# A change to a kernel

A Trainium2 kernel in raw Bass. Each change is traced through the code before it is run; then its result is given, and at the end why.

## The inputs

The reference program's inputs, by name, type and shape:

~~~text
x: float32 [16, 256, 256]
ctx_1024: float32 [16, 256, 256]
L0_attn_W_in: float32 [1024, 256]
L0_attn_b_in: float32 [1024]
L0_attn_conv_w: float32 [512, 1, 4]
L0_attn_conv_b: float32 [512]
L0_attn_W_ssm: float32 [32, 512]
L0_attn_b_ssm: float32 [32]
L0_attn_A: float32 [32, 32]
L0_attn_Bv: float32 [32]
L0_attn_Cv: float32 [32]
L0_attn_Dv: float32 [512]
L0_attn_W_out: float32 [256, 512]
L0_attn_b_out: float32 [256]
L0_xattn_Wq: float32 [256, 256]
L0_xattn_bq: float32 [256]
L0_xattn_Wk: float32 [256, 256]
L0_xattn_bk: float32 [256]
L0_xattn_Wv: float32 [256, 256]
L0_xattn_bv: float32 [256]
L0_xattn_Wo: float32 [256, 256]
L0_xattn_bo: float32 [256]
L0_ffn_Wr: float32 [256, 8]
L0_ffn_W1: float32 [8, 256, 1024]
L0_ffn_W2: float32 [8, 1024, 256]
~~~

## The kernel

This version passes the check below. Parts that the changes do not touch are left out, as marked.

~~~python
from contextlib import ExitStack
import concourse.bass as bass
from concourse import mybir
F32 = mybir.dt.float32
F32R = mybir.dt.float32r
BF16 = mybir.dt.bfloat16
I32 = mybir.dt.int32
U32 = mybir.dt.uint32
ALU = mybir.AluOpType
ACT = mybir.ActivationFunctionType
AX = mybir.AxisListType
P = 128
B, S, D = 16, 256, 256
H, NS, K = 512, 32, 4
NH, HD = 16, 16
E, CAP, F = 8, 640, 1024
NT = B * S
KD = D // P
# ... lines 19 to 26 left out
FAR = float(1 << 20)
ROW = D + 2
def need(eng, sem, value):
    if isinstance(value, int) and value <= 0:
        return
    eng.wait_ge(sem, value)
class Steps:
    def __init__(self, eng, sem, per_turn, turn):
        self.eng, self.sem, self.per_turn, self.turn, self.n = eng, sem, per_turn, turn, 0
    def done(self, instruction):
# ... lines 37 to 41 left out
def mixer_in(nc, T, PS, sem, c, dram):
    gated, s_all = c["gated"], c["s"]
# ... lines 44 to 51 left out
    conv = T("conv", [P, 2, G, S], F32)
    xh = T("xh", [P, 2, MH, GT], F32)
    sgate = T("sgate", [P, MH, GT], F32)
    u = T("u", [P, Q4, NC, B], F32)
    a_rep = T("a_rep", [NS, 2, P], F32)
    a_tr = T("a_tr", [NS, 2, NS], F32)
    b_col = T("b_col", [P, 1], F32)
    pw = T("pw", [P, L, NS], F32)
    cw = T("cw", [P, S], F32)
    gw = T("gw", [P, L], F32)
    w_end = T("w_end", [P, Q4, 4, NS], F32)
# ... lines 63 to 68 stand in the diff
    ps_pow = PS("ps_pow", [P, 512], F32)
    ps_end = PS("ps_end", [P, 512], F32)
    ps_s = PS("ps_s", [P, 512], F32)
    w_here, x_here, a_here = sem("w_here"), [sem("x_even"), sem("x_odd")], sem("a_here")
    xh_mm, gate_mm, u_mm = sem("xh_mm"), sem("gate_mm"), sem("u_mm")
    pad_ready, conv_ready, xh_ready = sem("pad_ready"), sem("conv_ready"), sem("xh_ready")
    gate_ready, gated_done, u_ready = sem("gate_ready"), sem("gated_done"), sem("u_ready")
    pads_zero, conv_step = sem("pads_zero"), sem("conv_step")
    pow_mm, pow_copied, tables, zeroed = sem("pow_mm"), sem("pow_copied"), sem("tables"), sem("zeroed")
    end_mm, ends_ready, s_mm, s_ready = sem("end_mm"), sem("ends_ready"), sem("s_mm"), sem("s_ready")
    LEVELS = 8
    n_loads = 6
    with nc.Block() as block:
        @block.sync
        def _(sp):
# ... lines 84 to 95 left out
            sp.dma_start(w_ssm[:], dram["w_ssm"].rearrange("(k p) n -> p k n", p=P)).then_inc(w_here, 16)
            sp.dma_start(bias_ssm[:], dram["b_ssm"]).then_inc(w_here, 16)
            def load_x(g, buf):
                sp.wait_ge(gate_mm, MH)
                sp.wait_ge(gate_mm, g * MH - MH)
                sp.dma_start(xt[:, buf], dram["x_t"][:, bass.ds(g * GT, GT)].rearrange("(k p) t -> p k t", p=P)
                             ).then_inc(x_here[buf], 16)
            with sp.Fori(1, NG // 2) as gg:
                load_x(gg * 2, 0)
                load_x(gg * 2 + 1, 1)
            for tile, source in c["loads"]:
# ... lines 107 to 117 stand in the diff
                    pool.wait_ge(gate_ready, MH * g + m + 1)
                    nc.gpsimd.tensor_tensor(gated[:, m, bass.ds(g * GT, GT)], xh[:, last, m, :], sgate[:, m, :],
                                            ALU.mult).then_inc(gated_done, 1)
            with pool.Fori(0, NG // 2) as gg:
                for half in range(2):
                    gate_group(gg * 2 + half, half)
        @block.tensor
        def _(pe):
            pe.wait_ge(a_here, 80)
            for level in range(LEVELS):
                n = 1 << level
# ... lines 129 to 131 left out
                pe.matmul(ps_pow[:, 0:n], a_rep[:, cur, :], cw[0:NS, 0:n], start=True, stop=True,
                          skip_group_check=True)
                if mats:
                    pe.matmul(ps_end[:, 0:n * NS], a_rep[:, cur, :],
                              pw[0:NS, 0:n, :].rearrange("p k n -> p (k n)"), start=True, stop=True,
                              skip_group_check=True)
                pe.matmul(ps_s[0:NS, 0:P], a_tr[:, cur, :], a_rep[:, cur, :], start=True, stop=True,
                          skip_group_check=True)
                pe.matmul(ps_s[0:NS, P:P + NS], a_rep[:, cur, 0:NS], a_tr[:, cur, :], start=True, stop=True,
                          skip_group_check=True).then_inc(pow_mm, 1)
# ... lines 142 to 178 left out
            for c4 in range(4):
                for q in range(Q4):
                    pe.matmul(ps_s[NS * c4:NS * (c4 + 1), 0:4 * B], w_loc[:, q, :], uc[:, q, c4],
                              start=(q == 0), stop=False, skip_group_check=True)
            pe.wait_ge(ends_ready, 1)
            for lag in range(4):
                mm = pe.matmul(ps_s[:, lag * B:4 * B], w_lag[:, lag].rearrange("p c n -> p (c n)"),
                               ends[:, 0:4 - lag, :].rearrange("p c b -> p (c b)"),
                               start=False, stop=(lag == 3), skip_group_check=True)
            mm.then_inc(s_mm, 1)
        @block.scalar
        def _(act):
            act.wait_ge(w_here, 16 * n_loads)
            act.wait_ge(pads_zero, 1)
            def silus(g, buf):
# ... lines 194 to 207 left out
                if not isinstance(g, int) or g >= 1:
# ... lines 209 to 215 left out
            def inject_out(g):
                act.wait_ge(u_mm, g + 1)
                src = ps_u[:].rearrange("p (b c q r) -> p r q c b", b=G, c=NC, q=Q4)
                for r in range(4):
                    rows = slice(NS * r, NS * (r + 1))
                    op = nc.scalar.activation(u[rows, :, :, bass.ds(g * G, G)], src[rows, r], ACT.Identity,
                                              bias=bias_ssm[rows, :])
# ... lines 223 to 230 left out
        def _(dve):
# ... lines 232 to 234 left out
            for level in range(LEVELS):
# ... lines 236 to 238 left out
                if n < S:
                    hi = min(2 * n, S)
                    last = nc.vector.tensor_copy(cw[:, n:hi], ps_pow[:, 0:hi - n])
# ... lines 242 to 251 left out
            for r in range(4):
                rows = slice(NS * r, NS * (r + 1))
                for q in range(Q4):
                    i = 4 * q + r
                    nc.vector.tensor_scalar(w_end[rows, q], pw[rows, L - 1 - i:L - i, :].to_broadcast([NS, 4, NS]),
                                            b_col[rows, 0:1], None, ALU.mult)
                    nc.vector.tensor_copy(w_loc[rows, q, i:L], gw[rows, 0:L - i])
                lags = w_lag[rows].rearrange("p a b n -> p (a b) n")
                last = nc.vector.tensor_copy(lags[:, r + 1:, 0:L],
                                             cw[rows, 1:1 + L * (L - 1 - r)].rearrange("p (l i) -> p l i", i=L))
            last.then_inc(tables, 1)
            def convolve(g):
                for m in range(MH):
# ... lines 265 to 269 left out
                    st.done(nc.vector.tensor_scalar(conv[:, b], xpad[:, b, :, 0:S], taps[:, m, 0:1],
                                                    bias_cv[:, m:m + 1], ALU.mult, ALU.add))
                    for k in range(1, K):
                        op = nc.vector.scalar_tensor_tensor(conv[:, b], xpad[:, b, :, k:k + S], taps[:, m, k:k + 1],
                                                            conv[:, b], ALU.mult, ALU.add)
                        if k < K - 1:
                            st.done(op)
# ... lines 277 to 282 left out
            for c4 in range(4):
                rows = slice(NS * c4, NS * (c4 + 1))
                last = nc.vector.tensor_copy(ends[rows], ps_end[rows, 0:NC * B].rearrange(
                    "p (cq c4 b) -> p c4 cq b", c4=4, b=B)[:, c4])
            last.then_inc(ends_ready, 1)
            dve.wait_ge(s_mm, 1)
            nc.vector.tensor_copy(s_all[:], ps_s[:, 0:4 * B].rearrange("p (c b) -> p c b", b=B)).then_inc(s_ready, 1)
            dve.wait_ge(s_ready, 1)
            dve.wait_ge(gated_done, MH * NG)
def attend(nc, T, PS, sem, c, dram):
    gated, s_all = c["gated"], c["s"]
    w, eye, ones, mask = c["w"], c["eye"], c["ones"], c["mask"]
    KT = S // P
    MR = 96
# ... lines 297 to 302 stand in the diff
    diag = T("diag", [P, 4, 64], F32)
    y = T("y", [P, MH, S], F32)
# ... lines 305 to 323 stand in the diff
    st3, mv3, ve3 = T("st3", [P, KT, 6], F32), T("mv3", [P, KT, 2], F32), T("ve3", [P, KT], F32)
    power = T("power", [P, KT], F32)
    lg, top, where = T("lg", [P, KT, E], F32), T("top", [P, KT, 8], F32), T("where", [P, KT, 8], U32)
    ntop, den, expert = T("ntop", [P, KT], F32), T("den", [P, KT], F32), T("expert", [P, KT], F32)
    el = T("el", [P, KT, E], F32)
    hot, carry = T("hot", [P, KT, E], BF16), T("carry", [P, E], BF16)
    tri, ones_b = T("tri", [P, P], BF16), T("ones_b", [P, P], BF16)
    sel, place = T("sel", [P, KT, E], F32), T("place", [P, KT], F32)
    over, slot0, slot = T("over", [P, KT], F32), T("slot0", [P, KT], F32), T("slot", [P, KT], F32)
    dest = T("dest", [P, 2, KT], I32)
# ... lines 334 to 336 left out
    ps_o = PS("ps_o", [P, 4, S], F32)
    ps_d = PS("ps_d", [P, 512], F32)
    ps_e = PS("ps_e", [P, 512], F32)
    hscr = c["hscr"]
    names = """setup_pool setup_dve setup_pe vo_row x_in0 x_in1 ctx_in0 ctx_in1 x_added
        sbc_mm k_mm v_mm wout_mm x1t_mm q_mm mt_mm diag_done y_done k_out q_out k_hi q_hi k_split q_split v_out r1_done var1_ready
        rstd1 x1_done x1_kept x1t_out m_out k_stored q_stored k_in00 k_in01 k_in10 k_in11 q_in00 q_in01 q_in10 q_in11
        m_in max_mm max_done att_mm exp_done pv_mm oraw_lo oraw_hi ot_mm on_done ont_mm ont_out oproj_mm r2_done
        var2_ready rstd2 x2_done x2t_mm x2t_out logit_mm lg_out top_out ntop_out sel_out place_out over_out den_done hot_ready cum_mm carry_ready
        var3_ready rstd3 dest_ready place_done pay_ready sent0 sent1 out_ready out_sent0 out_sent1
        d_step o_step r_step p_step stats1 stats2 stats3""".split()
# ... lines 348 to 361 left out
    def on(n, lag):
        return not isinstance(n, int) or 0 <= n - lag < B
    def use(j, per, parity):
        if isinstance(j, int):
# ... lines 366 to 369 left out
    def behind(n, h, slots):
        return (n - 2, h - slots, 2) if h >= slots else (n - 3, h - slots + NH, 3)
    with nc.Block() as block:
        @block.sync
        def _(sp):
# ... lines 375 to 385 left out
            def stack(j, p, lo):
                need(sp, s["att_mm"], (j - 2) * NH + HH * (lo + 1))
                heads = slice(HH * lo, HH * (lo + 1))
                for rows, src in ((slice(0, 32), slice(0, 32)), (slice(32, 48), slice(16, 32)),
                                  (slice(48, 64), slice(0, 16))):
                    sp.dma_start(kst[rows, p, heads, :].bitcast(F32), hscr[p, 0, lo][src]).then_inc(k_in[p][lo], 16)
                for rows in (slice(0, 32), slice(32, 64)):
                    sp.dma_start(qst[rows, p, heads, :].bitcast(F32), hscr[p, 1, lo]).then_inc(q_in[p][lo], 16)
            def store(j, p, which, split, stored):
                sp.wait_ge(split, j + 1)
                for m in range(KD):
                    sp.dma_start(hscr[p, which, m].rearrange("(c d) h t -> (d h) c t", c=2),
                                 half[:, :, m, :].bitcast(F32)).then_inc(stored, 16)
# ... lines 399 to 426 left out
            sp.wait_ge(s["y_done"], B)
            sp.dma_start(c["w1_raw"], dram["w1"][0:D, :].rearrange("(k p) f -> p k f", p=P)).then_inc(c["w1_in"], 16)
            sp.dma_start(c["w2_raw"], dram["w2"][0:F, :].rearrange("(k p) d -> p k d", p=P)).then_inc(c["w2_in"], 16)
# ... lines 430 to 432 left out
        def _(pool):
            nc.gpsimd.memset(power[:], -0.5).then_inc(s["setup_pool"], 1)
            pool.wait_ge(s["setup_pool"], 1)
            nc.gpsimd.memset(kst[64:P, :, :, :].bitcast(F32), 1.0).then_inc(s["setup_pool"], 1)
            pool.wait_ge(s["setup_pool"], 2)
            pool.wait_ge(c["rows_blank"], 16)
            def residual(j, p):
                pool.wait_ge(x_in[p], use(j, 16, p))
                own = Steps(pool, s["p_step"], 1, j)
                need(pool, s["r1_done"], j)
                own.done(nc.gpsimd.tensor_tensor(c["x2b"][:], xres[:],
                                                c["b_out"][:, None, :].to_broadcast([P, KT, D]), ALU.add))
# ... lines 445 to 451 stand in the diff
                if on(n, 0):
                    pool.wait_ge(s["var1_ready"], n + 1)
                    nc.gpsimd.tensor_tensor(ve1[:], ve1[:], power[:], ALU.pow).then_inc(s["rstd1"], 1)
                if on(n, 0):
                    pool.wait_ge(s["x1_done"], n + 1)
                    if isinstance(n, int) and n == 0:
                        pool.wait_ge(s["vo_row"], 1)
                    nc.gpsimd.tensor_tensor(gated[:, 0:KT, bass.ds(n * S, S)], x1[:],
                                            c["b_o"][:, None, :].to_broadcast([P, KT, D]), ALU.add
                                            ).then_inc(s["x1_kept"], 1)
                    split_lo(n, s["k_hi"], s["k_split"])
                if on(n, 4):
# ... lines 464 to 468 left out
                    for t in range(KT):
                        op = nc.gpsimd.tensor_scalar(c["twice"][:, p, t, :], pay[:, p, t, 0:D], mv3[:, t, 0:1],
                                                     ve3[:, t:t + 1], ALU.subtract, ALU.mult)
# ... lines 472 to 474 left out
                if on(n, 4):
# ... lines 476 to 478 left out
                    for t in range(KT):
                        nc.gpsimd.indirect_dma_start(
                            out=dram["rows"], out_offset=bass.IndirectOffsetOnAxis(ap=dest[:, p, t:t + 1], axis=0),
                            in_=pay[:, p, t, :], in_offset=None, bounds_check=E * CAP - 1, oob_is_err=False,
# ... lines 483 to 493 left out
        def _(pe):
# ... lines 495 to 506 left out
            def keys(j, p, m):
# ... lines 508 to 510 left out
                for k in range(KD):
                    mm = pe.matmul(ps_d[:, m * S:(m + 1) * S], w["k"][:, k, m * P:(m + 1) * P], ctx[:, p, k, :],
                                   start=(k == 0), stop=(k == KD - 1), skip_group_check=True)
                if m == KD - 1:
                    mm.then_inc(s["k_mm"], 1)
            def values(j, p, t, dense):
                if t == 0 and dense is not None:
                    pe.wait_ge(s["q_out"], dense + 1)
                for k in range(KD):
                    mm = pe.matmul(ps_d[:, t * D:(t + 1) * D], ctx[:, p, k, t * P:(t + 1) * P], w["v"][:, k, :],
                                   start=(k == 0), stop=(k == KD - 1), skip_group_check=True)
                if t == KT - 1:
                    mm.then_inc(s["v_mm"], 1)
            def mixer_out(j, t):
                if t == 0:
                    pe.wait_ge(s["y_done"], j + 1)
                for m in range(MH):
                    mm = pe.matmul(ps_d[:, t * D:(t + 1) * D], y[:, m, t * P:(t + 1) * P], w["out"][:, m, :],
                                   start=(m == 0), stop=(m == MH - 1), skip_group_check=True)
                if t == KT - 1:
                    mm.then_inc(s["wout_mm"], 1)
            def turn(ps, src, done):
# ... lines 533 to 535 left out
                mm.then_inc(done, 1)
            def queries(j, m):
                if m == 0:
                    pe.wait_ge(s["x1t_out"], j + 1)
                for k in range(KD):
                    mm = pe.matmul(ps_d[:, m * S:(m + 1) * S], w["q"][:, k, m * P:(m + 1) * P], x1t[:, k, :],
                                   start=(k == 0), stop=(k == KD - 1), skip_group_check=True)
                if m == KD - 1:
                    mm.then_inc(s["q_mm"], 1)
            def maxima_rows(j, p):
                pe.wait_ge(s["max_done"], NH * j + NH)
                for t in range(KT):
                    mm = pe.transpose(ps_m[0:NH, p, 0, t * P:(t + 1) * P], nmax[:, p, t, :], eye[:])
                mm.then_inc(s["mt_mm"], 1)
            def scores(j, p, h):
                if h % HH == 0:
                    pe.wait_ge(q_in[p][h // HH], use(j, QIN, p))
                    pe.wait_ge(k_in[p][h // HH], use(j, KIN, p))
                if h == 2:
                    need(pe, s["m_out"], j)
                else:
                    need(pe, s["max_done"], NH * j + (h if h == 1 else h - 1))
                for t in range(KT):
                    mm = pe.matmul(ps_m[:, (h + (h > 0) + p) % 2, t, :], qst[0:MR, p, h, t * P:(t + 1) * P],
                                   kst[0:MR, p, h, :], start=True, stop=True, skip_group_check=True)
                mm.then_inc(s["max_mm"], 1)
            def scores_t(j, p, h):
                if h == 0:
                    pe.wait_ge(s["m_in"], j * 16 + 16)
                need(pe, s["exp_done"], NH * j + h - 1)
                for t in range(KT):
# ... lines 567 to 583 stand in the diff
                    pe.wait_ge(s["oraw_hi"], j + 1)
                    need(pe, s["place_done"], j)
                else:
                    pe.wait_ge(s["on_done"], 2 * j + 1)
                for g in range(4):
                    mm = pe.transpose(ps_e[:, g * P:(g + 1) * P], oraw[:, g, t * P:(t + 1) * P], eye[:])
                mm.then_inc(s["ot_mm"], 1)
            def project_out(j, t):
                if t == 0:
                    pe.wait_ge(s["ont_out"], j + 1)
                for k in range(KD):
                    mm = pe.matmul(ps_e[:, t * D:(t + 1) * D], ont[:, k, t * P:(t + 1) * P], w["o"][:, k, :],
                                   start=(k == 0), stop=(k == KD - 1), skip_group_check=True)
                if t == KT - 1:
                    mm.then_inc(s["oproj_mm"], 1)
            def router(j):
                pe.wait_ge(s["x2t_out"], j + 1)
                for t in range(KT):
                    for k in range(KD):
                        mm = pe.matmul(ps_e[:, t * E:(t + 1) * E], x2t[:, k, t * P:(t + 1) * P], w["r"][:, k, :],
                                       start=(k == 0), stop=(k == KD - 1), skip_group_check=True)
                mm.then_inc(s["logit_mm"], 1)
            def count(j):
                pe.wait_ge(s["hot_ready"], j + 1)
                need(pe, s["carry_ready"], j)
                for t in range(KT):
                    here = ps_e[:, t * E:(t + 1) * E]
                    pe.matmul(here, tri[:], hot[:, t, :], start=True, stop=False, skip_group_check=True)
                    if t:
                        pe.matmul(here, ones_b[:], hot[:, 0, :], start=False, stop=False, skip_group_check=True)
                    mm = pe.matmul(here, ones_b[:], carry[:], start=False, stop=True, skip_group_check=True)
                mm.then_inc(s["cum_mm"], 1)
            def step(n, p):
                q = 1 - p
                for h in range(NH):
# ... lines 619 to 622 left out
                    j, head, lag = behind(n, h, AL)
                    if on(n, lag):
                        scores_t(j, p if lag == 2 else q, head)
# ... lines 626 to 641 left out
                        count(n - 4)
                    if h in (7, 9) and on(n, 3):
                        sums_by_query(n - 3, (h - 7) // 2)
                    if h == 11 and on(n, 3):
                        pe.wait_ge(s["on_done"], 2 * (n - 3) + 2)
                        turn(ps_e, onrm, s["ont_mm"])
                    if h in (12, 13) and on(n, 3):
                        project_out(n - 3, h - 12)
                    if h == 1 and on(n, 4):
                        pe.wait_ge(s["x2_done"], n - 3)
                        turn(ps_e, pay[:, p], s["x2t_mm"])
# ... lines 653 to 660 stand in the diff
            act.wait_ge(c["loaded"], 16 * len(c["loads"]))
            def add_bias(bias, out):
                for m in range(KD):
                    op = nc.scalar.activation(kq[:, m, :], ps_d[:, m * S:(m + 1) * S], ACT.Identity,
                                              bias=bias[:, m:m + 1])
                op.then_inc(out, 1)
# ... lines 667 to 675 stand in the diff
                               ).then_inc(done, 1)
            def step(n, p):
                q = 1 - p
                for h in range(NH):
                    if h == 1 and on(n, 2):
                        act.wait_ge(s["mt_mm"], n - 1)
                        need(act, s["m_in"], 16 * (n - 2))
                        nc.scalar.copy(mrow[:], ps_m[0:NH, p, 0, :]).then_inc(s["m_out"], 1)
                    if h == 4 and on(n, 0):
                        split_hi(n, s["k_out"], s["k_hi"], s["q_stored"], 32 * n)
# ... lines 686 to 699 left out
                    if h == 6 and on(n, 0):
                        act.wait_ge(s["x1t_mm"], n + 1)
                        nc.scalar.copy(x1t[:].rearrange("p k t -> p (k t)"), ps_d[:]).then_inc(s["x1t_out"], 1)
                    if h == WL and on(n, 3):
                        sums_out(n - 3, 1, s["oraw_hi"])
                    if h == 8 and on(n, 0):
                        act.wait_ge(s["q_mm"], n + 1)
                        act.wait_ge(s["k_split"], n + 1)
                        if isinstance(n, int) and n == 0:
                            act.wait_ge(s["setup_dve"], 7)
# ... lines 710 to 731 stand in the diff
        @block.vector
        def _(dve):
            nc.vector.memset(vals[:, :, :, :, HD:VW], 1.0).then_inc(s["setup_dve"], 1)
            nc.vector.memset(carry[:], 0.0).then_inc(s["setup_dve"], 1)
            nc.vector.memset(qst[64:P, :, :, :].bitcast(F32), 0.0).then_inc(s["setup_dve"], 1)
            dve.wait_ge(c["loaded"], 16 * len(c["loads"]))
            nc.vector.tensor_scalar(w["q"][:], w["q"][:], SCALE, None, ALU.mult).then_inc(s["setup_dve"], 1)
            nc.vector.tensor_scalar(bq[:], c["b_q"][:], SCALE, None, ALU.mult).then_inc(s["setup_dve"], 1)
            nc.vector.tensor_copy(tri[:], c["tri"][:]).then_inc(s["setup_dve"], 1)
            nc.vector.tensor_copy(ones_b[:], ones[:]).then_inc(s["setup_dve"], 1)
# ... lines 742 to 746 left out
            def stats(st, src, stats_done):
                for t in range(KT):
                    op = nc.vector.bn_stats(st[:, t, :], src[:, t, 0:D])
                op.then_inc(stats_done, 1)
            def mean_var(chain, st, mv, stats_done, batch):
# ... lines 752 to 755 left out
                chain.done(op)
            def step(n, p):
# ... lines 758 to 762 left out
                for h in range(NH):
                    if on(n, 1):
                        dve.wait_ge(s["max_mm"], NH * (n - 1) + h + 1)
                        nc.vector.tensor_reduce(nmax[:, q, :, h], ps_m[:, (h + (h > 0) + q) % 2], AX.X, ALU.max,
                                                negate=True).then_inc(s["max_done"], 1)
                    if h == 0 and on(n, 0):
                        dve.wait_ge(s["wout_mm"], n + 1)
                        dve.wait_ge(s["x_added"], n + 1)
                        nc.vector.tensor_tensor(r1[:].rearrange("p t d -> p (t d)"), ps_d[:],
                                                c["x2b"][:].rearrange("p t d -> p (t d)"), ALU.add
                                                ).then_inc(s["r1_done"], 1)
                    if h == 0 and on(n, 4):
                        dve.wait_ge(s["rstd2"], i + 1)
# ... lines 776 to 782 stand in the diff
                    if h == 0 and on(n, 0):
                        dve.wait_ge(s["r1_done"], n + 1)
                        stats(st1, r1, s["stats1"])
                    if h == 1 and on(n, 0):
                        mean_var(dc, st1, mv1, s["stats1"], n)
                        nc.vector.tensor_scalar(ve1[:], mv1[:, :, 1], EPS, None, ALU.add).then_inc(s["var1_ready"], 1)
                    if h == 2 and on(n, 4):
                        dve.wait_ge(s["x2_done"], i + 1)
                        need(dve, s["out_ready"], i)
                        stats(st3, pay[:, p], s["stats3"])
                    if h == 3 and on(n, 0):
                        dve.wait_ge(s["rstd1"], n + 1)
                        need(dve, s["x1_kept"], n)
                        for t in range(KT):
                            op = nc.vector.tensor_scalar(x1[:, t, :], r1[:, t, :], mv1[:, t, 0:1], ve1[:, t:t + 1],
                                                         ALU.subtract, ALU.mult)
# ... lines 799 to 803 left out
                    if h == 3 and on(n, 4):
                        dve.wait_ge(s["logit_mm"], i + 1)
                        nc.vector.tensor_copy(lg[:].rearrange("p t e -> p (t e)"), ps_e[:, 0:KT * E]).then_inc(s["lg_out"], 1)
# ... lines 807 to 811 left out
                    if h == 4 and on(n, 4):
# ... lines 813 to 816 left out
                        rc.done(op)
                        rc.done(nc.vector.tensor_copy(expert[:], where[:, :, 0]))
# ... lines 819 to 821 left out
                        rc.done(nc.vector.tensor_scalar(slot0[:], expert[:], float(CAP), -1.0, ALU.mult, ALU.add))
                    if h == 6 and on(n, 4):
                        dve.wait_ge(s["cum_mm"], n - 3)
                        nc.vector.tensor_tensor(sel[:].rearrange("p t e -> p (t e)"), ps_e[:, 0:KT * E],
# ... lines 826 to 832 left out
                    if h == 8 and on(n, 4):
                        dve.wait_ge(s["place_out"], n - 3)
                        nc.vector.tensor_scalar(over[:], place[:], float(CAP), FAR, ALU.is_gt, ALU.mult)
                        nc.vector.tensor_tensor(slot[:], slot0[:], place[:], ALU.add).then_inc(s["over_out"], 1)
                        dve.wait_ge(s["den_done"], n - 3)
                        nc.vector.reciprocal(pay[:, p, :, D + 1], den[:]).then_inc(s["pay_ready"], 1)
# ... lines 839 to 841 left out
                    if h in (8, 10) and on(n, 3):
                        t = (h - 8) // 2
                        dve.wait_ge(s["ot_mm"], 2 * j + t + 1)
                        if t == 0:
                            need(dve, s["ont_mm"], j)
                        o4 = ps_e[:].rearrange("p (h w) -> p h w", w=VW)
                        oc.done(nc.vector.reciprocal(rec[:], o4[:, :, HD]))
                        nc.vector.tensor_tensor(onrm[:, t].rearrange("p (h d) -> p h d", d=HD), o4[:, :, 0:HD],
                                                rec[:, :, None].to_broadcast([P, NH, HD]), ALU.mult
                                                ).then_inc(s["on_done"], 1)
# ... lines 852 to 861 stand in the diff
                    if h == 11 and on(n, -1):
                        need(dve, s["sbc_mm"], n + 1)
                        nc.vector.tensor_tensor(diag[:], s_all[:, :, bass.ds(n + 1, 1)].to_broadcast([P, 4, 64]),
                                                mask[:, None, :].to_broadcast([P, 4, 64]), ALU.mult
                                                ).then_inc(s["diag_done"], 1)
                    if h == 13 and on(n, -1):
                        dve.wait_ge(s["sbc_mm"], n + 2)
                        for m in range(MH):
                            op = nc.vector.scalar_tensor_tensor(y[:, m, :], ps_d[:, 0:S], c["d_col"][:, m:m + 1],
                                                                gated[:, m, bass.ds((n + 1) * S, S)], ALU.add, ALU.mult)
                        op.then_inc(s["y_done"], 1)
            run(dve, step)
            dve.wait_ge(s["carry_ready"], B)
def experts(nc, T, PS, sem, c, dram):
    eye = c["eye"]
    TS = CAP // P
    FT = F // P
    HC = CAP // 2
    HI, LO = 0, 1
    PARTS = ((HI, HI), (HI, LO), (LO, HI))
    gated = c["gated"]
# ... lines 883 to 889 stand in the diff
    hid = T("hid", [P, 2, FT, CAP], F32R)
    st, mv, ve = T("st4", [P, TS, 6], F32), T("mv4", [P, TS, 2], F32), T("ve4", [P, TS], F32)
    power = T("power4", [P, TS], F32)
    token = T("token", [P, 2, TS], I32)
    ps_t = PS("ps_t", [P, 2, 512], F32)
    ps_h = PS("ps_h", [P, 2, 2, 512], F32)
    ps_y = PS("ps_y", [P, 2, 512], F32)
    names = """rows_in0 rows_in1 turn_mm turn_hi turn_lo hid_mm hid_hi hid_lo w1_hi w1_lo w2_hi w2_lo out_mm res_done
        var_ready rstd new_done sent0 sent1 step3 token_done setup3 stats_done""".split()
    s = {n: sem("e_" + n) for n in names}
    rows_in, sent = ([s[n + str(i)] for i in range(2)] for n in ("rows_in", "sent"))
    w1_in, w2_in = c["w1_in"], c["w2_in"]
    TURNS = (TS + 1) // 2
    def use(e, per, parity):
        if isinstance(e, int):
            return (e // 2 + 1) * per
        return e * (per // 2) + (per if parity == 0 else per // 2)
    def run(eng, step):
        step(0, 0)
        step(1, 1)
        with eng.Fori(1, E // 2 - 1) as i:
            step(i * 2, 0)
            step(i * 2 + 1, 1)
        step(E - 2, 0)
        step(E - 1, 1, last=True)
    def flat(x):
        return x.rearrange("p a b -> p (a b)")
    with nc.Block() as block:
        @block.sync
        def _(sp):
            def step(e, p, last=False):
                first = isinstance(e, int) and e == 0
                if not first:
                    sp.wait_ge(s["setup3"], 1)
                    sp.wait_ge(s["w1_lo"], e)
                    sp.dma_start(w1_raw, dram["w1"][bass.ds(e * D, D), :].rearrange("(k p) f -> p k f", p=P)
# ... lines 926 to 928 left out
                    sp.dma_start(w2_raw, dram["w2"][bass.ds(e * F, F), :].rearrange("(k p) d -> p k d", p=P)
                                 ).then_inc(w2_in, 16)
                    sp.wait_ge(s["setup3"], 1)
                need(sp, s["res_done"], (e - 1) * TS)
                need(sp, s["token_done"], e - 1)
                sp.dma_start(rows[:, p], dram["rows"][bass.ds(e * CAP, CAP), :].rearrange("(t p) r -> p t r", p=P)
# ... lines 935 to 937 left out
        def _(pe):
            def turn_rows(e, p):
                pe.wait_ge(rows_in[p], use(e, 16, p))
                for i in range(TURNS):
                    need(pe, s["turn_lo"], e * TURNS + i - 1)
                    for t in range(2 * i, min(2 * i + 2, TS)):
                        for k in range(KD):
                            mm = pe.transpose(ps_t[:, (p * TURNS + i) % 2, (t % 2) * D + k * P:(t % 2) * D + (k + 1) * P],
                                              rows[:, p, t, k * P:(k + 1) * P], eye[:])
# ... lines 947 to 959 left out
            def down(e, p):
                pe.wait_ge(s["w2_lo"], e + 1)
                pe.wait_ge(s["hid_lo"], (e + 1) * FT)
                for t in range(TS):
                    need(pe, s["res_done"], e * TS + t - 1)
# ... lines 965 to 976 left out
        def turned(e, p, i):
            n = min(2, TS - 2 * i)
            src = ps_t[:, (p * TURNS + i) % 2, 0:n * D].rearrange("p (t k c) -> p t k c", t=n, k=KD)
            return src, [xt[:, part, p, :, 2 * i * P:(2 * i + n) * P].rearrange("p k (t c) -> p t k c", t=n)
                         for part in range(2)]
        @block.scalar
        def _(act):
            def x_hi(e, p):
                for i in range(TURNS):
# ... lines 986 to 988 left out
                    nc.scalar.copy(dst[HI], src).then_inc(s["turn_hi"], 1)
            def w1_hi(e, p):
                act.wait_ge(w1_in, 16 * e + 16)
                need(act, s["hid_mm"], (e - 1) * FT)
                nc.scalar.copy(flat(w1[HI][:, p]), flat(w1_raw)).then_inc(s["w1_hi"], 1)
            def w2_hi(e, p):
                act.wait_ge(w2_in, 16 * e + 16)
                need(act, s["out_mm"], (e - 1) * TS)
                nc.scalar.copy(flat(w2[HI][:, p]), flat(w2_raw)).then_inc(s["w2_hi"], 1)
# ... lines 998 to 1000 left out
            def step(e, p, last=False):
                for f in range(FT):
                    act.wait_ge(s["hid_mm"], e * FT + f + 1)
                    need(act, s["out_mm"], e * TS)
# ... lines 1005 to 1012 left out
        def _(dve):
            def x_lo(e, p):
                for i in range(TURNS):
                    dve.wait_ge(s["turn_hi"], e * TURNS + i + 1)
                    src, dst = turned(e, p, i)
                    nc.vector.tensor_tensor(dst[LO], src, dst[HI].bitcast(F32), ALU.subtract).then_inc(s["turn_lo"], 1)
            def w1_lo(e, p):
                dve.wait_ge(s["w1_hi"], e + 1)
                nc.vector.tensor_tensor(flat(w1[LO][:, p]), flat(w1_raw), flat(w1[HI][:, p]).bitcast(F32),
                                        ALU.subtract).then_inc(s["w1_lo"], 1)
            def mean_var(e, p):
# ... lines 1024 to 1026 left out
                for t in range(TS):
                    op = nc.vector.bn_aggr(mv[:, t, :], st[:, t, :])
                chain.done(op)
                need(dve, sent[p], use(e, 16 * TS, p) - 16 * TS)
                nc.vector.tensor_copy(token[:, p, :], rows[:, p, :, D]).then_inc(s["token_done"], 1)
                nc.vector.tensor_scalar(ve[:], mv[:, :, 1], EPS, None, ALU.add).then_inc(s["var_ready"], 1)
            def norm(e, p, t):
                if t == 0:
                    dve.wait_ge(s["rstd"], e + 1)
                op = nc.vector.tensor_scalar(new[:, p, t, :], res[:, t, :], mv[:, t, 0:1], ve[:, t:t + 1],
                                             ALU.subtract, ALU.mult)
                if t == TS - 1:
# ... lines 1039 to 1041 left out
            def step(e, p, last=False):
                before = not isinstance(e, int) or e > 0
                for f in range(FT):
                    dve.wait_ge(s["hid_hi"], e * FT + f + 1)
                    nc.vector.scalar_tensor_tensor(
                        hid[:, LO, f, :].rearrange("p (c n) -> p c n", c=2), ps_h[:, f % 2, :, 0:HC], 0.0,
                        hid[:, HI, f, :].rearrange("p (c n) -> p c n", c=2).bitcast(F32), ALU.max, ALU.subtract
                    ).then_inc(s["hid_lo"], 1)
                    if f == 0 and before:
                        mean_var(e - 1, 1 - p)
                    if 1 < f < 2 + TS and before:
# ... lines 1053 to 1055 left out
                for t in range(TS):
                    dve.wait_ge(s["out_mm"], e * TS + t + 1)
                    nc.vector.scalar_tensor_tensor(res[:, t, :], ps_y[:, (p + t) % 2, 0:D], rows[:, p, t, D + 1:D + 2],
                                                   rows[:, p, t, 0:D], ALU.mult, ALU.add).then_inc(s["res_done"], 1)
                    dve.wait_ge(s["res_done"], e * TS + t + 1)
                    op = nc.vector.bn_stats(st[:, t, :], res[:, t, :])
                    if t == TS - 1:
# ... lines 1063 to 1066 left out
            mean_var(E - 1, 1)
            for t in range(TS):
                norm(E - 1, 1, t)
        @block.gpsimd
        def _(pool):
            nc.gpsimd.memset(power[:], -0.5).then_inc(s["setup3"], 1)
            pool.wait_ge(s["setup3"], 1)
            def w2_lo(e, p):
                pool.wait_ge(s["w2_hi"], e + 1)
                nc.gpsimd.tensor_tensor(flat(w2[LO][:, p]), flat(w2_raw), flat(w2[HI][:, p]).bitcast(F32),
                                        ALU.subtract).then_inc(s["w2_lo"], 1)
            w2_lo(0, 0)
            def send(e, p):
# ... lines 1080 to 1084 left out
                for t in range(TS):
                    nc.gpsimd.indirect_dma_start(
                        out=dram["out"], out_offset=bass.IndirectOffsetOnAxis(ap=token[:, p, t:t + 1], axis=0),
                        in_=new[:, p, t, :], in_offset=None, bounds_check=NT - 1, oob_is_err=False,
                    ).then_inc(sent[p], 16)
            def step(e, p, last=False):
                if not isinstance(e, int) or e > 0:
# ... lines 1092 to 1094 left out
            run(pool, step)
            send(E - 1, 1)
            pool.wait_ge(sent[0], E // 2 * TS * 16)
            pool.wait_ge(sent[1], E // 2 * TS * 16)
def decoder(nc, dram):
    with ExitStack() as whole:
        def keep(name, shape, dt):
            return whole.enter_context(nc.sbuf_tensor(name, shape, dt))
        def sem(name):
            return whole.enter_context(nc.semaphore(name))
        dram["rows"] = nc.dram_tensor("rows_dram", (E * CAP, ROW), F32, kind="Internal").ap()
# ... lines 1106 to 1113 stand in the diff
                return first_two.enter_context(nc.sbuf_tensor(name, shape, dt))
            def load(name, shape, pattern=None, **kw):
                tile = hold(name + "_sb", shape)
                source = dram[name] if pattern is None else dram[name].rearrange(pattern, **kw)
# ... lines 1118 to 1124 stand in the diff
            c["w"]["out"] = load("w_out", [P, MH, D], "(k p) n -> p k n", p=P)
            c["w"]["r"] = load("w_r", [P, KD, E], "(k p) n -> p k n", p=P)
            c["bv_rep"] = load("bv_rep", [P, KD, P], "(k p) n -> p k n", p=P)
            for n, width in (("ones", P), ("mask", 64), ("tri", P), ("kinds", E), ("tokens", NT // P),
                             ("b_out", D), ("b_o", D), ("d_col", MH), ("b_k", KD), ("b_q", KD)):
# ... lines 1130 to 1136 stand in the diff
                        return own.enter_context(nc.sbuf_tensor(name, shape, dt))
                    def bank(name, shape, dt):
                        return own.enter_context(nc.psum_tensor(name, shape, dt))
                    def flag(name):
                        return own.enter_context(nc.semaphore(name))
                    for name, shape in before.items():
                        c[name] = tile(name, shape, F32)
                    part(nc, tile, bank, flag, c, dram)
        with ExitStack() as own:
            def tile(name, shape, dt):
                return own.enter_context(nc.sbuf_tensor(name, shape, dt))
# ... lines 1148 to 1152 left out
def laid_out(inputs):
# ... lines 1154 to 1161 left out
    arrays = {
        "x": a("x").reshape(NT, D), "x_t": a("x").reshape(NT, D).T, "ctx_t": a("ctx_1024").reshape(NT, D).T,
# ... lines 1164 to 1172 left out
        "w_r": a(ffn + "Wr"), "w1": a(ffn + "W1").reshape(E * D, F), "w2": a(ffn + "W2").reshape(E * F, D),
# ... lines 1174 to 1183 left out
    arrays["kinds"] = np.tile(np.arange(E, dtype=one), (P, 1))
    arrays["tokens"] = np.arange(NT, dtype=one).reshape(NT // P, P).T
# ... lines 1186 to 1190 left out
def kernel(**inputs):
# ... lines 1192 to 1197 left out
    for name, v in laid_out(inputs).items():
        arrays["in_" + name] = v
        dram[name] = nc.dram_tensor("in_" + name, v.shape, _mybir.dt.from_np(v.dtype), kind="ExternalInput").ap()
    dram["out"] = nc.dram_tensor("out_rows", (NT, D), _mybir.dt.from_np(_np.dtype("float32")), kind="ExternalOutput").ap()
# ... lines 1202 to 1204 left out
~~~

## The check

Each version is built for the chip and then run in the instruction-level simulator with its race detector on. The run must end, and the outputs must be finite and agree with the reference within bounds. A version can fail by a data race, a semaphore race, a deadlock, NaN or inf, wrong values, a read of memory that it has not written, or a refusal by the build. The simulator fills memory that was never written with NaN and refuses most reads of bytes that still belong to an earlier tile.

## Change 1, to the kernel above

~~~diff
--- before.py
+++ after.py
@@ -63,6 +63,7 @@
     w_loc = T("w_loc", [P, Q4, NS], F32)
     w_lag = T("w_lag", [P, 4, 4, NS], F32)
     ends = T("ends", [P, 4, B], F32)
+    blank = T("blank", [P, ROW], F32)
     ps_xh = PS("ps_xh", [P, 2, 512], F32)
     ps_gate = PS("ps_gate", [P, 2, 512], F32)
     ps_u = PS("ps_u", [P, 512], F32)
@@ -107,11 +108,12 @@
                 sp.dma_start(tile, source).then_inc(c["loaded"], 16)
             sp.wait_ge(c["blank_ready"], 2)
             sp.dma_start(dram["rows"].rearrange("(t p) r -> p t r", p=P),
-                         c["blank"][:, None, :].to_broadcast([P, E * CAP // P, ROW])).then_inc(c["rows_blank"], 16)
+                         blank[:, None, :].to_broadcast([P, E * CAP // P, ROW])).then_inc(c["rows_blank"], 16)
+            sp.wait_ge(c["rows_blank"], 16)
         @block.gpsimd
         def _(pool):
-            nc.gpsimd.memset(c["blank"][:, 0:D], 0.0).then_inc(c["blank_ready"], 1)
-            nc.gpsimd.memset(c["blank"][:, D:ROW], FAR).then_inc(c["blank_ready"], 1)
+            nc.gpsimd.memset(blank[:, 0:D], 0.0).then_inc(c["blank_ready"], 1)
+            nc.gpsimd.memset(blank[:, D:ROW], FAR).then_inc(c["blank_ready"], 1)
             def gate_group(g, last):
                 for m in range(MH):
                     pool.wait_ge(xh_ready, MH * g + m + 1)
@@ -297,6 +299,8 @@
     HH = NH // 2
     VW = 2 * HD
     AL, WL = 3, 5
+    PV = 4
+    NG4 = NH // PV
     SCALE = HD ** -0.5
     xres = T("xres", [P, KT, D], F32)
     ctx = T("ctx", [P, 2, KD, S], F32)
@@ -305,19 +309,16 @@
     r1 = T("r1", [P, KT, D], F32)
     x1 = T("x1", [P, KT, D], F32)
     x1t = T("x1t", [P, KD, S], F32)
-    kq = T("kq", [P, KD, S], F32)
     half = T("half", [P, 2, KD, S], F32R)
     qst = T("qst", [P, 2, NH, S], F32R)
     kst = T("kst", [P, 2, NH, S], F32R)
     vals = T("vals", [P, 2, KT, NH, VW], F32)
     nmax = T("nmax", [P, 2, KT, NH], F32)
     mrow = T("mrow", [NH, S], F32R)
-    pt = T("pt", [P, 2, KT, S], F32)
+    pt = T("pt", [P, 2 * PV, KT, S], F32)
     oraw = T("oraw", [P, 4, S], F32)
     rec = T("rec", [P, NH], F32)
-    onrm = T("onrm", [P, KT, D], F32)
-    ont = T("ont", [P, KD, S], F32)
-    x2t = T("x2t", [P, KD, S], F32)
+    kq, onrm, ont, x2t, r2 = (gated[:, 2:4, i * S:(i + 1) * S] for i in range(5))
     pay = T("pay", [P, 2, KT, ROW], F32)
     st1, mv1, ve1 = T("st1", [P, KT, 6], F32), T("mv1", [P, KT, 2], F32), T("ve1", [P, KT], F32)
     st2, mv2, ve2 = T("st2", [P, KT, 6], F32), T("mv2", [P, KT, 2], F32), T("ve2", [P, KT], F32)
@@ -445,7 +446,7 @@
                 nc.gpsimd.tensor_tensor(c["x2b"][:], c["x2b"][:], xres[:], ALU.add).then_inc(s["x_added"], 1)
             def split_lo(j, hi, done):
                 pool.wait_ge(hi, j + 1)
-                nc.gpsimd.tensor_tensor(half[:, 1], kq[:], half[:, 0].bitcast(F32), ALU.subtract).then_inc(done, 1)
+                nc.gpsimd.tensor_tensor(half[:, 1], kq, half[:, 0].bitcast(F32), ALU.subtract).then_inc(done, 1)
             residual(0, 0)
             def step(n, p):
                 q = 1 - p
@@ -567,17 +568,18 @@
                     mm = pe.matmul(ps_a[:, h % 2, t, :], kst[:, p, h, t * P:(t + 1) * P], qst[:, p, h, :],
                                    start=True, stop=True, skip_group_check=True)
                 mm.then_inc(s["att_mm"], 1)
-            def weigh(j, p, h):
-                pe.wait_ge(s["exp_done"], NH * j + h + 1)
-                if h == 0:
+            def weigh(j, p, g):
+                pe.wait_ge(s["exp_done"], NH * j + PV * (g + 1))
+                if g == 0:
                     pe.wait_ge(s["v_out"], j + 1)
                     need(pe, s["oraw_lo"], j)
-                if h == HH:
+                if g == NG4 // 2:
                     need(pe, s["oraw_hi"], j)
                 for t in range(KT):
-                    mm = pe.matmul(ps_o[VW * (h % 4):VW * (h % 4 + 1), h // 4, :], vals[:, p, t, h, :],
-                                   pt[:, h % 2, t, :],
-                                   start=(t == 0), stop=(t == KT - 1), skip_group_check=True)
+                    for i in range(PV):
+                        h = PV * g + i
+                        mm = pe.matmul(ps_o[VW * i:VW * (i + 1), g, :], vals[:, p, t, h, :], pt[:, h % (2 * PV), t, :],
+                                       start=(t == 0), stop=(t == KT - 1), skip_group_check=True)
                 mm.then_inc(s["pv_mm"], 1)
             def sums_by_query(j, t):
                 if t == 0:
@@ -653,8 +655,8 @@
                     if h == 2 and on(n, 4):
                         router(n - 4)
                     j, head, lag = behind(n, h, WL)
-                    if on(n, lag):
-                        weigh(j, p if lag == 2 else q, head)
+                    if head % PV == PV - 1 and on(n, lag):
+                        weigh(j, p if lag == 2 else q, head // PV)
             run(pe, step)
         @block.scalar
         def _(act):
@@ -667,9 +669,9 @@
             def split_hi(j, out, hi, stored, before):
                 act.wait_ge(out, j + 1)
                 need(act, stored, before)
-                nc.scalar.copy(half[:, 0], kq[:]).then_inc(hi, 1)
+                nc.scalar.copy(half[:, 0], kq).then_inc(hi, 1)
             def sums_out(j, half_of, done):
-                act.wait_ge(s["pv_mm"], NH * j + HH * (half_of + 1))
+                act.wait_ge(s["pv_mm"], NG4 * j + NG4 // 2 * (half_of + 1))
                 need(act, s["ot_mm"], 2 * j)
                 two = slice(2 * half_of, 2 * half_of + 2)
                 nc.scalar.copy(oraw[:, two].rearrange("p g t -> p (g t)"), ps_o[:, two].rearrange("p g t -> p (g t)")
@@ -710,22 +712,22 @@
                         add_bias(bq, s["q_out"])
                     if h == 12 and on(n, 3):
                         act.wait_ge(s["ont_mm"], n - 2)
-                        nc.scalar.copy(ont[:].rearrange("p k t -> p (k t)"), ps_e[:]).then_inc(s["ont_out"], 1)
+                        nc.scalar.copy(ont, ps_e[:].rearrange("p (k t) -> p k t", k=KD)).then_inc(s["ont_out"], 1)
                     if h == 11 and on(n, 1):
                         act.wait_ge(s["v_mm"], n)
-                        need(act, s["pv_mm"], NH * (n - 2))
+                        need(act, s["pv_mm"], NG4 * (n - 2))
                         nc.scalar.copy(vals[:, q, :, :, 0:HD], ps_d[:].rearrange("p (t h d) -> p t h d", t=KT, h=NH)
                                        ).then_inc(s["v_out"], 1)
                     if h == WL + HH and on(n, 2):
                         sums_out(n - 2, 0, s["oraw_lo"])
                     if h == 2 and on(n, 4):
                         act.wait_ge(s["x2t_mm"], n - 3)
-                        nc.scalar.copy(x2t[:].rearrange("p k t -> p (k t)"), ps_e[:]).then_inc(s["x2t_out"], 1)
+                        nc.scalar.copy(x2t, ps_e[:].rearrange("p (k t) -> p k t", k=KD)).then_inc(s["x2t_out"], 1)
                     j, head, lag = behind(n, h, AL)
                     if on(n, lag):
                         act.wait_ge(s["att_mm"], NH * j + head + 1)
-                        need(act, s["pv_mm"], NH * j + head - 1)
-                        nc.scalar.activation(pt[:, head % 2].rearrange("p t q -> p (t q)"),
+                        need(act, s["pv_mm"], NG4 * j + head // PV - 1)
+                        nc.scalar.activation(pt[:, head % (2 * PV)].rearrange("p t q -> p (t q)"),
                                              ps_a[:, head % 2].rearrange("p t q -> p (t q)"), ACT.Exp
                                              ).then_inc(s["exp_done"], 1)
             run(act, step)
@@ -776,7 +778,7 @@
                         need(dve, sent[p], use(i, 32, p) - 32)
                         need(dve, s["out_ready"], i - 1)
                         for t in range(KT):
-                            op = nc.vector.tensor_scalar(pay[:, p, t, 0:D], c["r2"][:, t, :], mv2[:, t, 0:1],
+                            op = nc.vector.tensor_scalar(pay[:, p, t, 0:D], r2[:, t, :], mv2[:, t, 0:1],
                                                          ve2[:, t:t + 1], ALU.subtract, ALU.mult)
                         op.then_inc(s["x2_done"], 1)
                         nc.vector.tensor_copy(pay[:, p, :, D], c["tokens"][:, bass.ds(i * KT, KT)])
@@ -852,10 +854,12 @@
                     if h == 14 and on(n, 3):
                         dve.wait_ge(s["oproj_mm"], j + 1)
                         dve.wait_ge(s["x1_kept"], j + 1)
-                        nc.vector.tensor_tensor(c["r2"][:], ps_e[:].rearrange("p (t d) -> p t d", t=KT),
+                        if isinstance(n, int) and n == 3:
+                            dve.wait_ge(s["y_done"], 5)
+                        nc.vector.tensor_tensor(r2, ps_e[:].rearrange("p (t d) -> p t d", t=KT),
                                                 gated[:, 0:KT, bass.ds(j * S, S)], ALU.add).then_inc(s["r2_done"], 1)
                         dve.wait_ge(s["r2_done"], j + 1)
-                        stats(st2, c["r2"], s["stats2"])
+                        stats(st2, r2, s["stats2"])
                     if h == 15 and on(n, 3):
                         mean_var(oc, st2, mv2, s["stats2"], j)
                         nc.vector.tensor_scalar(ve2[:], mv2[:, :, 1], EPS, None, ALU.add).then_inc(s["var2_ready"], 1)
@@ -883,7 +887,7 @@
     w1_raw, w2_raw = c["w1_raw"], c["w2_raw"]
     res = gated[:, 0, 0:TS * D].rearrange("p (t d) -> p t d", t=TS)
     new = gated[:, 1, 0:2 * TS * D].rearrange("p (b t d) -> p b t d", b=2, t=TS)
-    rows = gated[:, 3, 0:2 * TS * ROW].rearrange("p (b t r) -> p b t r", b=2, t=TS)
+    rows = gated[:, 0, TS * D:TS * D + 2 * TS * ROW].rearrange("p (b t r) -> p b t r", b=2, t=TS)
     w1 = [T("w1_hi", [P, 2, KD, F], F32R), T("w1_lo", [P, 2, KD, F], F32R)]
     w2 = [T("w2_hi", [P, 2, FT, D], F32R), T("w2_lo", [P, 2, FT, D], F32R)]
     xt = T("xt3", [P, 2, 2, KD, CAP], F32R)
@@ -1106,8 +1110,8 @@
         c = {"eye": keep("eye", [P, P], F32), "w": {}}
         c["loads"] = [(c["eye"][:], dram["eye"])]
         c["gated"] = keep("gated", [P, MH, NT], F32)
-        c["w1_raw"] = c["gated"][:, 2, 0:NT // 2].rearrange("p (k f) -> p k f", k=KD)
-        c["w2_raw"] = c["gated"][:, 2, NT // 2:NT].rearrange("p (k d) -> p k d", d=D)
+        c["w1_raw"] = c["gated"][:, 2, NT // 2:NT].rearrange("p (k f) -> p k f", k=KD)
+        c["w2_raw"] = c["gated"][:, 3, NT // 2:NT].rearrange("p (k d) -> p k d", d=D)
         c["w1_in"], c["w2_in"] = sem("w1_in"), sem("w2_in")
         with ExitStack() as first_two:
             def hold(name, shape, dt=F32):
@@ -1118,7 +1122,6 @@
                 c["loads"].append((tile[:], source))
                 return tile
             c["s"] = hold("s_all", [P, 4, B])
-            c["blank"] = hold("blank", [P, ROW])
             c["hscr"] = nc.dram_tensor("halves_dram", (2, 2, KD, 2 * HD, P // HD, S), F32, kind="Internal").ap()
             for n in "qkvo":
                 c["w"][n] = load("w_" + n, [P, KD, D], "(k p) n -> p k n", p=P)
@@ -1130,7 +1133,7 @@
                 c[n] = load(n, [P, width])
             for n in ("loaded", "blank_ready", "rows_blank"):
                 c[n] = sem(n)
-            for part, before in ((mixer_in, {}), (attend, {"x2b": [P, S // P, D], "r2": [P, S // P, D],
+            for part, before in ((mixer_in, {}), (attend, {"x2b": [P, S // P, D],
                                                           "twice": [P, 2, S // P, D]})):
                 with ExitStack() as own:
                     def tile(name, shape, dt):
~~~

### Trace

1. The hunks, in order.
- `blank` becomes a tile of `mixer_in`; its DMA gains `sp.wait_ge(c["rows_blank"], 16)`; the memsets are renamed.
- `PV = 4`, `NG4 = 4`.
- `pt` grows from 2 to 8 slots; `kq, onrm, ont, x2t, r2` become views `gated[:, 2:4, i*S:(i+1)*S]`, i = 0..4.
- `split_lo` and `split_hi` read the view `kq`.
- `weigh` handles four heads per call, with `t` outside and `i` inside; `pv_mm` rises once per group.
- `pv_mm` waits in `sums_out`, the `vals` copy and the Exp are rescaled.
- `ont` and `x2t` copies are reshaped; `r2` replaces `c["r2"]`, with a wait `y_done >= 5` at n = 3.
- `rows` moves to row 0 of `gated`; `w1_raw` and `w2_raw` move to the upper halves of rows 2 and 3; `c["blank"]` and the `r2` tile go.

2. `blank`. Both memsets raise `blank_ready`, the DMA waits for 2, and the new wait for `rows_blank` at 16 holds the sync queue until the transfer has finished, before the tile's bytes go to `attend`.

3. What the views overlay. View i covers rows 2 and 3 of `gated`, columns of batch i. The mixer data there is read by `scalar_tensor_tensor(y[:, m, :], ..., gated[:, m, bass.ds((n + 1) * S, S)])` at h = 13 of step n, so batch i is read in step i−1, after which `y_done` is i+1. The first write of view i has to follow `y_done >= i+1`. `x1_kept` writes rows `0:KT` = 0:2 only and does not meet the views. All are fp32 SBUF, shape [128, 2, 256], legal for their engines.

4. `kq`, batch 0. The writer is `add_bias` on ScalarE. For queries, h = 8 waits `q_mm >= n+1`, which follows `x1t_out`, `r1_done`, `wout_mm` and `pe.wait_ge(s["y_done"], j + 1)`. The call for keys, which waits on `k_mm` and raises `k_out`, is in left-out lines. Whether the first key write follows `y_done >= 1` cannot be read from the printed lines. This one stays open.

5. `onrm`, batch 1. First written on VectorE at n = 3, h = 8. Batch 1 was read on VectorE at n = 0, h = 13. A same-engine wait exists between them: n = 1, h = 0 waits `wout_mm >= 2`, and `mixer_out(1, 0)` waited `y_done >= 2`.

6. `ont`, batch 2. First written on ScalarE at n = 3, h = 12; it needs `y_done >= 3`. ScalarE at n = 2, h = 6 waits `x1t_mm >= 3`, which TensorE issues after `mixer_out(2, 0)` waited `y_done >= 3`. The order holds.

7. `x2t`, batch 3. First written at n = 4, h = 2 after `x2t_mm >= 1`. ScalarE at n = 3, h = 8 waited `q_mm >= 4`, behind `y_done >= 4`. That covers the read of batch 3.

8. `r2`, batch 4. First written at n = 3, h = 14; batch 4 is read one slot earlier, at h = 13, raising `y_done` to 5. The new `dve.wait_ge(s["y_done"], 5)` orders them, provided `run` passes n = 3 as an integer; `run` is left out. The increment sits on the last op, m = 3; VectorE's queue is strict FIFO per the Trainium skill's page "PSUM — Partial Sum Buffer".

9. Is `weigh` reached on time? `behind(n, h, 5)` gives head = h−5 for h ≥ 5 (batch n−2) and h+11 below (batch n−3). Heads 3, 7 fall at h = 8, 12; heads 11, 15 at h = 0, 4 of the next step. Group 0 at h = 8 waits `exp_done >= 16j+4`; Exp of head 3 is at ScalarE's h = 6. Group 3 at h = 4 waits 16j+16; head 15 is at h = 2. Both counts are reachable.

10. `pt` reuse. Exp of head 8 writes slot 0, last read by group 0 of the same batch, which brings `pv_mm` to 4j+1; the wait is `4j + 8//4 − 1` = 4j+1. Head 0 writes slot 0, read by group 2 of batch j−1, count 4(j−1)+3 = 4j−1; the wait is 4j−1. Head 4: group 3 of j−1 gives 4j; the wait is 4j. Head 15 of j = 15: slot 7, group 1, 62; the wait is 60+3−1 = 62. The counts match.

11. Cycle? Exp head 8 (ScalarE h = 11) waits on group 0 (TensorE h = 8); head 12 (h = 15) on group 1 (h = 12); head 0 (h = 3) on group 2 (h = 0); head 4 (h = 7) on group 3 (h = 4). Each producer is three slots earlier. `sums_out(n−2, 0)` at h = 13 waits 4j+2, given at h = 12; `sums_out(n−3, 1)` at h = 5 waits 4j+4, given at h = 4. Group 0 needs `oraw_lo >= j`, raised at h = 13 of the previous step; group 2 at h = 0 needs `oraw_hi >= j`, raised at h = 5 of the previous step. No wait points forward.

12. `vals`. The copy at n, h = 11 writes parity q for batch n−1, last read for batch n−3; all its groups give 4(n−3)+4 = `NG4 * (n - 2)`, as written.

13. Interleaved accumulation. `ps_o` is [128, 4, 256] fp32: g = 0, 1 share one bank, g = 2, 3 the next. Within a call, i selects partitions 32i..32i+31, one quadrant each. The page "PSUM — Partial Sum Buffer" states that a first matmul clears bits only over the bank and the quadrants written, and that groups in different quadrants are independent. So t = 0 starts four groups, t = 1 adds to each. Group 1's start clears bits of group 0's finished columns, not data. All four use 128 rows, so they are column tiles, which may share a bank. ScalarE reads the first bank after 4j+2 while group 2 writes the other.

14. Raw weights. `w1_raw` is row 2, columns 2048..4095, `w2_raw` row 3, same columns; views end at 1280. The loads follow `sp.wait_ge(s["y_done"], B)`, after the last mixer read.

15. `rows` in `experts`: row 0, columns 1280 to 1280+2·5·258 = 3860 ≤ 4096, clear of `res` (0..1279), `new` (row 1) and both raw weights.

16. Space in `attend`. `pt` adds 6 × 2048 = 12288 bytes; five 2048-byte tiles and `blank` (1032) leave: 11272. Net growth is about 1 KiB; the total cannot be formed from the printed lines. `mixer_in` holds `blank` as before.

17. No printed line shows a fault. The riskiest new access is the first `r2` write over batch 4, closed by `dve.wait_ge(s["y_done"], 5)`. Open points are the first key write into `kq` and whether `run` passes n = 3 as an integer, both decided in left-out lines, and the 1 KiB of growth. The forecast is a pass, with a data race on `kq` as the likeliest alternative.

Verdict before the run: it passes the check (chance of passing: 66 in 100).

### Result

The version passed the check. It also gave the right result on a Trainium2 chip.

## Why change 1 passed

A near version failed with a data race:

~~~text
RaceCondition: Single-core race (core 0)
WRITE(gated) without proper synchronization with prior op READ(gated) which is DVE instruction #313, but this WRITE is only synchronized with DVE instructions through #309.
Prior Instruction I-5276 : DVE TensorScalarPtr out=[dt.float32@y_set+512:[[1024, 128], [1, 256]]] in=[dt.float32@ps_d_set:[[512, 128], [1, 256]], dt.float32@d_col_sb_set+2:[[4, 128], [1, 1]], dt.float32@gated_set+9216:[[16384, 128], [1, 256]]] op0=AluOpType.add reverse0=False op1=AluOpType.mult reverse1=False apply_transpose=False is_tensor_scalar_addr=False is_scalar_tensor_tensor=True is_tensor_tensor_scan=False negate_second_output=False 
[cut]
~~~

From that version to this one:

~~~diff
--- before.py
+++ after.py
@@ -855,4 +855,6 @@
                         dve.wait_ge(s["oproj_mm"], j + 1)
                         dve.wait_ge(s["x1_kept"], j + 1)
+                        if isinstance(n, int) and n == 3:
+                            dve.wait_ge(s["y_done"], 5)
                         nc.vector.tensor_tensor(r2, ps_e[:].rearrange("p (t d) -> p t d", t=KT),
                                                 gated[:, 0:KT, bass.ds(j * S, S)], ALU.add).then_inc(s["r2_done"], 1)
~~~

The tightest place is the first write of `r2`. The change makes it the view `gated[:, 2:4, i * S:(i + 1) * S]` with i = 4, which is rows 2 and 3, columns 1024 to 1279. These bytes hold the mixer data of batch 4 until VectorE reads them at n = 3, h = 13, into `y[:, m, :]`. The first `r2` write follows one slot later on the same engine, at h = 14.

The message names that read. In I-5276, `gated_set+9216` is 2 × 4096 + 1024, so row 2, batch 4; `d_col_sb_set+2` and `y_set+512` also give m = 2. The write is cut from the message; the one printed write to these bytes in `attend` is the `tensor_tensor` into `r2`, whose view starts at that element, and the added wait stands directly before it.

The message shows the rule for VectorE: a write after a read on this engine needs a semaphore wait that covers the read, or an explicit drain. The waits on `oproj_mm` and `x1_kept` do not reach it; the write was synchronized only through #309, and the read is #313. `dve.wait_ge(s["y_done"], 5)` waits for the increment on the last read of batch 4. From n = 4 on, the wait on `wout_mm` at h = 0 already lies behind that count. Before the change `r2` was a tile of its own. The near version on a chip: not run.

The trace in hindsight. Step 8 decided it: it placed the read of batch 4 at n = 3, h = 13, the first `r2` write at h = 14, and closed the pair with `dve.wait_ge(s["y_done"], 5)`, the line that the near version lacks. Steps 4 to 8 rested on left-out lines, among them the key call of `add_bias`, the call sites of `turn` and `mixer_out`, and `run`. The two runs show that n = 3 arrives as an integer, since the guarded wait removes the race. The pass settles that the detector found no race on the first key write into `kq`, and that the net growth of 1016 bytes in step 16 fits.

To carry over. When scratch tiles become views of a buffer whose old contents are still being read batch by batch, find for each view its first write and the last read of the old data, and check that a semaphore wait that covers that read, or on the same engine an explicit drain, lies between them, also where both run on VectorE.
